# A change to a kernel

A Trainium2 kernel in raw Bass. Each change is traced through the code before it is run; then its result is given, and at the end why.

## The inputs

From the reference program:

~~~python
kernel_name = 'mk_macaron_d1_jaxref_r8_10ee32'
_drawn_inputs = setup_inputs
def setup_inputs(seed: int=0):
    np.random.seed(seed)
    _w = jnp.asarray
    def _L0_attn_setup():
        import jax, jax.numpy as jnp
        import numpy as np
        HEADS = 16
        DIM_HEAD = 64
        B, T, C = (4, 256, 128)
        def apply_rope(x):
            d = x.shape[-1]
            seq_len = x.shape[1]
            inv_freq = 1.0 / 10000.0 ** (jnp.arange(0, d, 2, dtype=jnp.float32) / d)
            pos = jnp.arange(seq_len, dtype=jnp.float32)
            ang = pos[:, None] * inv_freq[None, :]
            sin = jnp.sin(ang)[None]
            cos = jnp.cos(ang)[None]
            x1, x2 = (x[..., 0::2], x[..., 1::2])
            rot = jnp.stack([x1 * cos - x2 * sin, x1 * sin + x2 * cos], axis=-1)
            return rot.reshape(x.shape)
        key = jax.random.key(seed)
        ks = jax.random.split(key, 6)
        inner = HEADS * DIM_HEAD
        w = 0.02
        return {'x': jax.random.normal(ks[0], (B, T, C), dtype=jnp.float32), 'Wq': jax.random.normal(ks[1], (C, inner), dtype=jnp.float32) * w, 'Wk': jax.random.normal(ks[2], (C, inner), dtype=jnp.float32) * w, 'Wv': jax.random.normal(ks[3], (C, inner), dtype=jnp.float32) * w, 'Wo': jax.random.normal(ks[4], (inner, C), dtype=jnp.float32) * w, 'bo': jnp.zeros((C,), dtype=jnp.float32)}
    _L0_attn_in = _L0_attn_setup()
    def _L0_ffn_setup():
        import jax, jax.numpy as jnp
        import numpy as np
        B, S, D = (4, 256, 128)
        E, F = (8, 512)
        key = jax.random.key(seed)
        ks = jax.random.split(key, 5)
        x = jax.random.normal(ks[0], (B, S, D), dtype=jnp.float32)
        switch_w = jax.random.normal(ks[1], (D, E), dtype=jnp.float32) * D ** (-0.5)
        switch_b = jnp.zeros((E,), dtype=jnp.float32)
        w1 = jax.random.normal(ks[2], (E, D, F), dtype=jnp.float32) * D ** (-0.5)
        b1 = jnp.zeros((E, F), dtype=jnp.float32)
        w2 = jax.random.normal(ks[3], (E, F, D), dtype=jnp.float32) * F ** (-0.5)
        b2 = jnp.zeros((E, D), dtype=jnp.float32)
        return {'x': x, 'switch_w': switch_w, 'switch_b': switch_b, 'w1': w1, 'b1': b1, 'w2': w2, 'b2': b2}
    _L0_ffn_in = _L0_ffn_setup()
    _d = {'L0_attn_x': _L0_attn_in['x'], 'L0_attn_Wq': _L0_attn_in['Wq'], 'L0_attn_Wk': _L0_attn_in['Wk'], 'L0_attn_Wv': _L0_attn_in['Wv'], 'L0_attn_Wo': _L0_attn_in['Wo'], 'L0_attn_bo': _L0_attn_in['bo'], 'L0_ffn_switch_w': _L0_ffn_in['switch_w'], 'L0_ffn_switch_b': _L0_ffn_in['switch_b'], 'L0_ffn_w1': _L0_ffn_in['w1'], 'L0_ffn_b1': _L0_ffn_in['b1'], 'L0_ffn_w2': _L0_ffn_in['w2'], 'L0_ffn_b2': _L0_ffn_in['b2']}
    _x0 = _d['L0_attn_x']
    _d['L0_attn_x'] = jax.random.normal(jax.random.fold_in(jax.random.key(seed), 1), (8, 512, 128), dtype=_x0.dtype)
    del _x0
    return _d
def setup_inputs(seed=0):
    import zlib
    import numpy as np
    out = dict(_drawn_inputs(seed))
    spreads = {'L0_attn_bo': (0.0, 0.1),
     'L0_ffn_switch_b': (0.0, 0.1),
     'L0_ffn_b1': (0.0, 0.297),
     'L0_ffn_b2': (0.0, 0.1)}
    factors = {'L0_attn_Wq': 8.0, 'L0_attn_Wk': 8.0, 'L0_attn_Wv': 3.143, 'L0_attn_Wo': 2.935}
    for name, (base, spread) in spreads.items():
        noise = np.random.default_rng([zlib.crc32(name.encode()), seed]).standard_normal(out[name].shape)
        drawn = base * np.exp(spread * noise) if base else spread * noise
        out[name] = jnp.asarray(drawn.astype(out[name].dtype))
    for name, factor in factors.items():
        out[name] = (out[name] * factor).astype(out[name].dtype)
    return out
~~~

## The kernel

This version passes the check below. Parts that the changes do not touch are left out, as marked.

~~~python
from contextlib import ExitStack
import numpy as np
import concourse.bass as bass
from concourse import mybir
B, T, D = 8, 512, 128
TILE = 128
NJ = T // TILE
N = B * T
HEADS, DH = 16, 64
PAIRS = HEADS // 2
EX, F = 8, 512
FC = F // 128
RING = 8
SLOTS = -(-(N // TILE + EX - 1) // RING) * RING
REGION = N + TILE
SPARE = SLOTS - N // TILE
# ... lines 17 to 22 stand in the diff
NG = 2 * len(SUPER)
def macaron_kernel(nc, x, wq, wk, wv, wo, bo, sw, sb_, w1, b1, w2, b2,
                   c_ident, c_mask, c_upper, c_rope, c_small, c_slots, out):
    f32, f32r, bf16, i32 = mybir.dt.float32, mybir.dt.float32r, mybir.dt.bfloat16, mybir.dt.int32
    ALU, ACT, AX = mybir.AluOpType, mybir.ActivationFunctionType, mybir.AxisListType
    ds = bass.ds
    ctx = ExitStack()
    with ctx:
        def sb(name, shape, dt=f32):
            return ctx.enter_context(nc.sbuf_tensor(name, shape, dt))
        def sem(name):
            return ctx.enter_context(nc.semaphore(name))
        region = nc.dram_tensor("routed_rows", [ROWS, ROW], f32).ap()
        x1 = nc.dram_tensor("x_after_ffn1", [N, D], f32).ap()
        ident = sb("ident", [128, 128])
# ... lines 38 to 42 left out
        rope = sb("rope", [128, 4, T])
        small = sb("small", [128, 2, NJ, EX])
        sbias = sb("sbias", [128, NJ, EX])
        slot_c = sb("slot_c", [1, SLOTS + SLOTS * EX + EX * EX + EX * 32])
        tokens = sb("tokens", [128, N // TILE], i32)
        bo_bc = sb("bo_bc", [128, D])
        swt = sb("swt", [128, EX])
        w1s = sb("w1s", [128, 2, EX * F], f32r)
        w2s = sb("w2s", [128, EX, FC, D])
        b1s = sb("b1s", [2, EX * F], f32r)
        b2s = sb("b2s", [2, EX * D], f32r)
# ... lines 54 to 64 stand in the diff
        var = sb("var", [128, NJ])
        rstd = sb("rstd", [128, NJ])
        mhalf = sb("mhalf", [128, NJ])
        xT = sb("xT", [128, T])
# ... lines 69 to 74 left out
        first = sb("first", [128, NJ])
        oh = sb("oh", [128, NJ, EX])
        ohb = sb("ohb", [128, NJ, EX], bf16)
        ohsum = sb("ohsum", [128, EX])
        cum = sb("cum", [128, EX])
# ... lines 80 to 86 stand in the diff
        ends = sb("ends", [1, EX])
# ... lines 88 to 93 left out
        QT = [sb(f"qT{i}", [128, T]) for i in range(2)]
        KT = [sb(f"kT{i}", [128, T]) for i in range(2)]
        cosq, sinq, cosk, sink = [sb(n, [128, T]) for n in ("x_cosq", "x_sinq", "x_cosk", "x_sink")]
        P = [sb(f"P{i}", [128, 512]) for i in range(3)]
        ge, ge2 = [P[i][0:1, 0:SLOTS * EX].rearrange("p (s e) -> p s e", e=EX) for i in range(2)]
        cmp32 = P[2][0:1, 0:EX * 32].rearrange("p (e s) -> p e s", s=32)
        PT = [sb(f"PT{i}", [128, 512]) for i in range(2)]
        V = [sb(f"V{i}", [128, NJ, 128]) for i in range(2)]
        O = [sb(f"O{i}", [128, NJ, 2, DH]) for i in range(2)]
# ... lines 103 to 108 stand in the diff
        flatV = [t[:, :, :].rearrange("p j d -> p (j d)") for t in V]
        flatO = [t[:, :, :, :].rearrange("p j h d -> p (j h d)") for t in O]
        XS = [t[:, 0:ROW] for t in (*QT, *KT, sinq, cosk, *flatV)]
# ... lines 112 to 115 left out
        OUT = [OT[:, 128 * i:128 * i + 128] for i in range(4)]
# ... lines 117 to 137 stand in the diff
            "proj_q", "proj_k", "proj_v", "q_read", "k_read", "v_read", "q_parts", "k_parts", "q_roped", "k_roped")]
        s_S, s_max, s_exp, s_T, s_pt, s_av, s_norm, s_ot, s_ote, s_wo, s_x2, s_bo = [sem("a_" + n) for n in (
            "scores", "max", "exp", "PT", "PT_out", "AV", "norm", "OT", "OT_out", "wo", "x2", "bo")]
        def wait(e, s, v):
            if not isinstance(v, int) or v > 0:
                e.wait_ge(s, v)
        def wait_here(e, s, v):
            wait(e, s, v)
            e.sem_inc(tick, 1)
# ... lines 147 to 150 left out
        for w, dst, k in ((wq, wqk, 0), (wk, wqk, 2), (wv, wvs, 0)):
            for h in range(2):
                cols = slice(512 * h, 512 * h + 512)
                chunks.append((w[:, cols], dst[:, k, cols], dst[:, k + 1, cols]))
# ... lines 155 to 176 stand in the diff
            last.then_inc(done, 1)
        def act_xT(e, n, bankT):
            e.wait_ge(r_t, n + 1)
            wait(e, r_lg, n)
            nc.scalar.activation(xT[:, :], bankT[:, :], ACT.Copy).then_inc(r_xt, 1)
        def pe_logits(e, n, bankL):
            e.wait_ge(r_xt, n + 1)
            for j in range(NJ):
                last = nc.tensor.matmul(bankL[:, EX * j:EX * j + EX], xT[:, 128 * j:128 * j + 128], swt[:, :],
                                        start=True, stop=True)
            last.then_inc(r_lg, 1)
        def dve_route(e, n, bankL):
# ... lines 189 to 205 left out
            V_.tensor_copy(cumb[:, :], cum[:, :]).then_inc(r_oh, 1)
        def act_exp(e, n):
            e.wait_ge(r_d, n + 1)
            nc.scalar.activation(lexp[:, :, :], ldiff[:, :, :], ACT.Exp).then_inc(r_ex, 1)
        def pe_rank(e, n, bankR):
            e.wait_ge(r_oh, n + 1)
            R = bankR[:, 0:NJ * EX]
            nc.tensor.matmul(R, onesb[:, :], cumb[:, :].unsqueeze(1).broadcast_to([128, NJ, EX]), start=True, stop=False)
            for j in range(NJ - 1):
                nc.tensor.matmul(bankR[:, EX * (j + 1):NJ * EX], onesb[:, :],
                                 ohb[:, j:j + 1, :].broadcast_to([128, NJ - 1 - j, EX]), start=False, stop=False)
            nc.tensor.matmul(R, upperb[:, :], ohb[:, :, :], start=False, stop=True).then_inc(r_rk, 1)
# ... lines 218 to 224 stand in the diff
            V_.tensor_tensor(cum[:, :], cum[:, :], ohsum[:, :], ALU.add)
            V_.drain()
            V_.tensor_reduce(posf[:, :], rk[:, :, :], AX.X, ALU.add)
            e.wait_ge(r_ex, n + 1)
# ... lines 229 to 234 left out
            V_.tensor_copy(pos[par][:, :], posf[:, :]).then_inc(r_pos, 1)
        def pool_scatter(e, n, par):
            wait_here(e, r_pos, n + 1)
            for j in range(NJ):
                nc.gpsimd.indirect_dma_start(region, bass.IndirectOffsetOnAxis(ap=pos[par][:, j:j + 1], axis=0),
                                             PL[par][:, j, :], None).then_inc(r_sc[par], 16)
# ... lines 241 to 243 left out
        def dve_table(e, k):
# ... lines 245 to 273 left out
            V_.tensor_tensor(sl_r[:, :], sl_r[:, :], jota, ALU.add)
            V_.tensor_copy(slot_expert[:, :], sl_e[:, :])
            V_.drain()
# ... lines 277 to 283 stand in the diff
                e.dma_start(region[ds(row, TILE), :], pad[:, :]).then_inc(r_pad, 16)
        def stepped(engine, step, lag):
            for j in range(RING):
# ... lines 287 to 292 left out
        def tile_at(j, lo=0):
            return not isinstance(j, int) or lo <= j < SLOTS
        def uses(k, j, ring):
            return j // ring + (k * (SLOTS // ring) + 1)
        def expert_of(engine, j):
            return engine.value_load(slot_expert[0:1, ds(j, 1)], min_val=0, max_val=EX - 1)
        def experts_sp(e, k):
            e.wait_ge(r_pad, 16 * EX * (k + 1))
            if k == 0:
                e.wait_ge(spare_st, 16 * SPARE)
            def step(j, s):
                wait_here(e, e_o, k * SLOTS + j - (RING - 1))
                row = nc.sync.value_load(slot_row[0:1, ds(j, 1)], min_val=0, max_val=ROWS - TILE)
                e.dma_start(XS[s], region[ds(row, TILE), :]).then_inc(e_ld[s], 16)
            stepped(nc.sync, step, 0)
        def experts_pe(e, k):
            J = k * SLOTS
            def tx(j, s):
# ... lines 311 to 318 stand in the diff
                hi, lo = w1s[:, 0, ds(ex * F, F)], w1s[:, 1, ds(ex * F, F)]
# ... lines 320 to 322 left out
                nc.tensor.matmul(bS[s][:, :], onesr[:, :], b1s[:, ds(ex * F, F)], start=False, stop=True).then_inc(e_h, 1)
            def hidden_T(j, s):
                e.wait_ge(e_g, J + j + 1)
                wait(e, e_ge, J + j - 1)
                for c in range(FC):
# ... lines 328 to 335 stand in the diff
                    nc.tensor.matmul(bY[:, 0:D], GT[s % 4][:, 128 * c:128 * c + 128],
# ... lines 337 to 351 stand in the diff
            def split(j, s):
                e.wait_ge(e_tx, J + j + 1)
                wait(e, e_h, J + j - 1)
                nc.vector.tensor_copy(XH[s % 2][:, :], bJ[:, 0:128])
                nc.vector.drain()
                nc.vector.tensor_tensor(XL[s % 2][:, :], bJ[:, 0:128], XH[s % 2][:, :], ALU.subtract).then_inc(e_xs, 1)
            def last(j, s):
# ... lines 359 to 362 left out
                nc.vector.scalar_tensor_tensor(OUT[s % 4], bY[:, 0:D], XS[s][:, GATE:GATE + 1], XS[s][:, XX:XX + D],
                                               ALU.mult, ALU.add).then_inc(e_o, 1)
# ... lines 365 to 406 left out
        def idx(b, p):
            return b * PAIRS + p
# ... lines 409 to 415 stand in the diff
            nc.tensor.matmul(bJ[:, :], W[:, o, :], xTb[:, 1, :], start=False, stop=False)
            nc.tensor.matmul(bJ[:, :], W[:, o + 1, :], xTb[:, 0, :], start=False, stop=True)\
                .then_inc(s_pq if which == "q" else s_pk, 1)
        def pe_proj_v(pair):
            hi, lo = wvs[:, 0, ds(pair * 128, 128)], wvs[:, 1, ds(pair * 128, 128)]
            for j in range(NJ):
                o_, c = bJ[:, 128 * j:128 * j + 128], slice(128 * j, 128 * j + 128)
                nc.tensor.matmul(o_, xTb[:, 0, c], hi, start=True, stop=False)
                nc.tensor.matmul(o_, xTb[:, 0, c], lo, start=False, stop=False)
                last = nc.tensor.matmul(o_, xTb[:, 1, c], hi, start=False, stop=True)
            last.then_inc(s_pv, 1)
        def pe_scores(e, i, par, g):
# ... lines 428 to 433 left out
            S = bS[g % 3]
            for qt, c0, nb in SUPER[g % 3]:
                nc.tensor.matmul(S[:, c0:c0 + 128 * nb], QT[par][h, 128 * qt:128 * qt + 128], KT[par][h, 0:128 * nb],
                                 start=True, stop=False)
                last = nc.tensor.matmul(S[:, c0 + 128 * (nb - 1):c0 + 128 * nb], identb[:, :], maskb[:, :],
                                        start=False, stop=True)
            last.then_inc(s_S, 1)
        def pe_PT(e, i, g):
# ... lines 442 to 445 left out
            for c in range(w):
                last = nc.tensor.transpose(bT[g % 2][:, 128 * c:128 * c + 128], P[g % 3][:, 128 * c:128 * c + 128], ident[:, :])
            last.then_inc(s_T, 1)
        def pe_AV(e, i, par, g):
            G_ = i * NG + g
            e.wait_ge(s_pt, G_ + 1)
            if g == 0:
                e.wait_ge(s_vr, i + 1)
                wait(e, s_norm, i)
            hh = g // 3
            for qt, c0, nb in SUPER[g % 3]:
                u = 4 * hh + qt
                for kb in range(nb):
                    last = nc.tensor.matmul(bO[:, DH * u:DH * u + DH], PT[g % 2][:, c0 + 128 * kb:c0 + 128 * kb + 128],
                                            V[par][:, kb, DH * hh:DH * hh + DH], start=(kb == 0), stop=(kb == nb - 1))
# ... lines 461 to 467 stand in the diff
        def pe_Wo(e, i, pair, batch, final):
            e.wait_ge(s_ote, i + 1)
            first_ = isinstance(pair, int) and pair == 0
            if first_:
                wait(e, s_x2, batch)
            for j in range(NJ):
                last = nc.tensor.matmul(bY[:, 128 * j:128 * j + 128], OT[:, 128 * j:128 * j + 128],
# ... lines 475 to 530 stand in the diff
            pe_proj_v(0)
            pe_scores(e, 0, 0, 0)
# ... lines 533 to 541 stand in the diff
            e.wait_ge(r_oh, B + 8)
            pe_rank(e, B + 7, bJ)
        def dve_max(e, i, par, g):
            e.wait_ge(s_S, i * NG + g + 1)
            for qt, c0, nb in SUPER[g % 3]:
                u = 4 * (g // 3) + qt
                last = nc.vector.tensor_reduce(nmax[par][:, u:u + 1], bS[g % 3][:, c0:c0 + 128 * nb], AX.X, ALU.max, negate=True)
            last.then_inc(s_max, 1)
        swap = [c ^ 1 for c in range(32)]
        def dve_rope(e, n, which):
            done, free, read, parts = (s_pq, s_qt, s_qr, s_qv) if which == "q" else (s_pk, s_kt, s_kr, s_kv)
            C_, S_, o = (cosq, sinq, 0) if which == "q" else (cosk, sink, 2)
            e.wait_ge(done, n + 1)
            wait(e, free, n)
            nc.vector.tensor_tensor(C_[:, :], bJ[:, :], rope[:, o, :], ALU.mult)
            nc.vector.stream_shuffle(S_[:, :], bJ[:, :], mask=swap).then_inc(read, 1)
            e.wait_ge(read, n + 1)
            nc.vector.tensor_tensor(S_[:, :], S_[:, :], rope[:, o + 1, :], ALU.mult).then_inc(parts, 1)
        def dve_x2(e, b1_):
            e.wait_ge(s_wo, b1_ * PAIRS)
            e.wait_ge(s_bo, b1_)
# ... lines 563 to 569 stand in the diff
                nc.vector.reciprocal(rinv[:, :], rsum[par][:, :])
                nc.vector.drain()
                nc.vector.tensor_tensor(O[par][:, :, :, :].rearrange("p j h d -> p h j d"),
                                        bO[:, :].rearrange("p (h j d) -> p h j d", h=2, j=NJ),
                                        rinv[:, :].rearrange("p (h j) -> p h j", h=2).unsqueeze(3).broadcast_to([128, 2, NJ, DH]),
                                        ALU.mult).then_inc(s_norm, 1)
            def body(b, p, s, peeled):
# ... lines 577 to 607 stand in the diff
            def exps(i, par, g):
                G_ = i * NG + g
                e.wait_ge(s_max, G_ + 1)
                wait(e, s_T, G_ - 2)
                for qt, c0, nb in SUPER[g % 3]:
                    u = 4 * (g // 3) + qt
                    last = nc.scalar.activation(P[g % 3][:, c0:c0 + 128 * nb], bS[g % 3][:, c0:c0 + 128 * nb], ACT.Exp,
                                                bias=nmax[par][:, u:u + 1], accum_out=rsum[par][:, u:u + 1])
                last.then_inc(s_exp, 1)
            def pt_out(i, g):
                G_ = i * NG + g
                e.wait_ge(s_T, G_ + 1)
                wait(e, s_av, G_ - 1)
                w = 128 * sum(nb for _, _, nb in SUPER[g % 3])
                nc.scalar.activation(PT[g % 2][:, 0:w], bT[g % 2][:, 0:w], ACT.Copy).then_inc(s_pt, 1)
            def v_out(n, par):
                e.wait_ge(s_pv, n + 1)
                wait(e, s_av, (n - 1) * NG)
                nc.scalar.activation(V[par][:, :, :], bJ[:, :].rearrange("p (j d) -> p j d", j=NJ), ACT.Copy).then_inc(s_vr, 1)
            def ot_out(i):
# ... lines 628 to 654 stand in the diff
            ot_out(B * PAIRS - 1)
            act_xT(e, B + 7, bJ)
            act_exp(e, B + 7)
        def pool_attention(e):
            def add(n, par, which):
                parts, done, dst, C_, S_ = (s_qv, s_qt, QT, cosq, sinq) if which == "q" else (s_kv, s_kt, KT, cosk, sink)
# ... lines 661 to 741 stand in the diff
        @block.scalar
        def _(act):
# ... lines 744 to 749 left out
            def high(c):
                act.wait_ge(raw_ld[c % 2], 16 * (c // 2 + 1))
                nc.scalar.activation(chunks[c][1], raw[c % 2][:, :], ACT.Copy).then_inc(raw_hi, 1)
                if c + 1 >= 2 and c + 1 < NCH:
                    act.wait_ge(raw_lo, c)
                    act.dma_start(raw[(c + 1) % 2][:, :], chunks[c + 1][0]).then_inc(raw_ld[(c + 1) % 2], 16)
            act.wait_ge(w2_ld, 64)
            nc.scalar.activation(bias_hl[:, 0, :], bias_raw[:, :], ACT.Copy).then_inc(bias_hi, 1)
            high(0)
            for b in range(B):
                act_xT(act, b, bJ)
                act_exp(act, b)
                if b < NCH - 1:
                    high(b + 1)
            for c in range(B + 1, NCH):
# ... lines 765 to 773 stand in the diff
            all_meet(act, 3)
        @block.gpsimd
        def _(pool):
# ... lines 777 to 783 left out
            nc.gpsimd.dma_start(identb[:, :], c_ident).then_inc(bias_ld, 16)
# ... lines 785 to 792 left out
                nc.gpsimd.dma_start(b2s[r:r + 1, :].rearrange("o (a c) -> o a c", c=8).bitcast(f32), bias_hl[:, r, 32:40].bitcast(f32)).then_inc(bias_ld, 16)
# ... lines 794 to 811 stand in the diff
            all_meet(pool, 3)
# ... lines 813 to 839 stand in the diff
            all_meet(dve, 2)
            experts_dve(dve, 1)
# ... lines 842 to 854 stand in the diff
            pe.wait_ge(r_tab, 1)
            pe.wait_ge(raw_lo, EX)
# ... lines 857 to 867 stand in the diff
            all_meet(pe, 2)
# ... lines 869 to 872 left out
def _constants():
# ... lines 874 to 880 left out
    rope = np.stack([cos * scale, sin * scale, cos, sin], 1).astype(f)
    e = np.arange(EX, dtype=f)
    small = np.zeros((128, 2, NJ, EX), f)
# ... lines 884 to 913 left out
~~~

## The check

Each version is built for the chip and then run in the instruction-level simulator with its race detector on. The run must end, and the outputs must be finite and agree with the reference within bounds. A version can fail by a data race, a semaphore race, a deadlock, NaN or inf, wrong values, a read of memory that it has not written, or a refusal by the build. The simulator fills memory that was never written with NaN and refuses most reads of bytes that still belong to an earlier tile.

## Change 1, to the kernel above

~~~diff
--- before.py
+++ after.py
@@ -17,6 +17,7 @@
 ROWS = EX * REGION + SPARE * TILE
 XN, XX, GATE, TOK, ROW = 0, D, 2 * D, 2 * D + 1, 2 * D + 2
 NOWHERE = 1 << 20
+NPL = 4
 EPS = 1e-5
 MASKED = -1e30
 SUPER = [[(3, 0, 4)], [(0, 0, 1), (2, 128, 3)], [(1, 0, 2)]]
@@ -54,11 +55,10 @@
         wqk = sb("wqk", [128, 4, HEADS * DH], f32r)
         wvs = sb("wvs", [128, 2, HEADS * DH], f32r)
         wos = sb("wos", [128, PAIRS, D])
-        xnT = sb("xnT", [128, 2, N], f32r)
         raw = [sb(f"raw{i}", [128, 512]) for i in range(2)]
         bias_hl = sb("bias_hl", [128, 2, 40], f32r)
         bias_raw = sb("bias_raw", [128, 40])
-        PL = [sb(f"payload{i}", [128, NJ, ROW]) for i in range(2)]
+        PL = [sb(f"payload{i}", [128, NJ, ROW]) for i in range(NPL)]
         pad = sb("pad", [128, ROW])
         stats = sb("stats", [128, NJ, 6])
         mv = sb("mv", [128, NJ, 2])
@@ -80,7 +80,7 @@
         cumb = sb("cumb", [128, EX], bf16)
         rk = sb("rk", [128, NJ, EX])
         posf = sb("posf", [128, NJ])
-        pos = [sb(f"pos{i}", [128, NJ], i32) for i in range(2)]
+        pos = [sb(f"pos{i}", [128, NJ], i32) for i in range(NPL)]
         cnt = sb("cnt", [1, EX])
         tiles_e = sb("tiles_e", [1, EX])
         tri = sb("tri", [1, EX, EX])
@@ -103,6 +103,7 @@
         OT = sb("OT", [128, T])
         WS = [sb(f"WS{i}", [128, 4, 128], f32r) for i in range(2)]
         xTb = sb("xTb", [128, 2, T], f32r)
+        xTn = sb("xTn", [128, 2, T], f32r)
         nmax = [sb(f"nmax{i}", [128, 8]) for i in range(2)]
         rsum = [sb(f"rsum{i}", [128, 8]) for i in range(2)]
         rinv = sb("rinv", [128, 8])
@@ -117,21 +118,22 @@
         out_tok = [sb(f"out_tok{i}", [128, 1], i32) for i in range(4)]
         bank = [ctx.enter_context(nc.psum_tensor(f"bank{i}", [128, 512], f32)) for i in range(8)]
         bS, bT, bJ, bO, bY = bank[0:3], bank[3:5], bank[5], bank[6], bank[7]
-        c_ld, raw_ld0, raw_ld1, raw_hi, raw_lo = [sem(n) for n in (
-            "consts_loaded", "raw_loaded0", "raw_loaded1", "raw_high", "raw_low")]
+        c_ld, c_ld2, raw_ld0, raw_ld1, raw_hi, raw_lo = [sem(n) for n in (
+            "consts_loaded", "late_consts_loaded", "raw_loaded0", "raw_loaded1", "raw_high", "raw_low")]
         raw_ld = [raw_ld0, raw_ld1]
         prep, bias_hi, bias_lo, bias_ld, w2_ld = [sem(n) for n in (
             "prep", "bias_high", "bias_low", "bias_rows", "w2_loaded")]
         spare_st = sem("spare_rows_stored")
-        x_ld = [sem("x_loaded0"), sem("x_loaded1")]
-        r_sc = [sem("rows_scattered0"), sem("rows_scattered1")]
-        r_var, r_rstd, r_xn, r_t, r_xt, r_lg, r_d, r_ex, r_oh, r_rk, r_pos, r_cnt, r_tab, r_pad = [sem("router_" + n) for n in (
-            "var", "rstd", "normed", "transposed", "xT", "logits", "diff", "exp", "onehot", "rank", "pos", "counts", "table", "padded")]
+        x_ld = [sem(f"x_loaded{i}") for i in range(NPL)]
+        r_sc = [sem(f"rows_scattered{i}") for i in range(NPL)]
+        r_var, r_rstd, r_xn, r_t, r_xt, r_lg, r_d, r_ex, r_oh, r_rk, r_rkr, r_pos, r_cnt, r_tab, r_pad = [sem("router_" + n) for n in (
+            "var", "rstd", "normed", "transposed", "xT", "logits", "diff", "exp", "onehot", "rank", "rank_read", "pos", "counts", "table", "padded")]
         e_ld = [sem(f"tile_loaded{i}") for i in range(RING)]
         e_sc = [sem(f"tile_scattered{i}") for i in range(4)]
         e_tx, e_xs, e_h, e_g, e_gt, e_ge, e_y, e_o = [sem("expert_" + n) for n in (
             "xT", "xsplit", "hidden", "gelu", "hiddenT", "hiddenT_out", "y", "out")]
-        l_t, l_hi, l_lo = [sem("ln_" + n) for n in ("transposed", "high", "low")]
+        l_var, l_rstd, l_xn, l_t, l_hi, l_lo = [sem("ln_" + n) for n in (
+            "var", "rstd", "normed", "transposed", "high", "low")]
         ws_ld = [sem("ws_loaded0"), sem("ws_loaded1")]
         xb_ld, tick, phase = sem("xTb_loaded"), sem("tick"), sem("phase")
         s_pq, s_pk, s_pv, s_qr, s_kr, s_vr, s_qv, s_kv, s_qt, s_kt = [sem("a_" + n) for n in (
@@ -155,22 +157,24 @@
         NCH = len(chunks)
         def xrows(src, b):
             return src.rearrange("(b j p) d -> b p j d", p=TILE, j=NJ)[ds(b, 1)].rearrange("o p j d -> p (o j) d")
-        def pool_rstd(e, m):
-            e.wait_ge(r_var, m + 1)
-            nc.gpsimd.tensor_tensor(rstd[:, :], var[:, :], mhalf[:, :], ALU.pow).then_inc(r_rstd, 1)
-        def dve_norm(e, m, par):
+        for_router, for_attention = (r_var, r_rstd, r_xn), (l_var, l_rstd, l_xn)
+        def pool_rstd(e, m, use):
+            e.wait_ge(use[0], m + 1)
+            nc.gpsimd.tensor_tensor(rstd[:, :], var[:, :], mhalf[:, :], ALU.pow).then_inc(use[1], 1)
+        def dve_stats(par, use):
             for j in range(NJ):
                 nc.vector.bn_stats(stats[:, j, :], PL[par][:, j, XX:XX + D])
             nc.vector.drain()
             for j in range(NJ):
                 nc.vector.bn_aggr(mv[:, j, :], stats[:, j, :])
             nc.vector.drain()
-            nc.vector.tensor_scalar(var[:, :], mv[:, :, 1], EPS, None, ALU.add).then_inc(r_var, 1)
-            e.wait_ge(r_rstd, m + 1)
+            nc.vector.tensor_scalar(var[:, :], mv[:, :, 1], EPS, None, ALU.add).then_inc(use[0], 1)
+        def dve_norm(e, m, par, use):
+            e.wait_ge(use[1], m + 1)
             for j in range(NJ):
                 last = nc.vector.tensor_scalar(PL[par][:, j, XN:XN + D], PL[par][:, j, XX:XX + D],
                                                mv[:, j, 0:1], rstd[:, j:j + 1], ALU.subtract, ALU.mult)
-            last.then_inc(r_xn, 1)
+            last.then_inc(use[2], 1)
         def pe_norm_T(par, bankT, done):
             for j in range(NJ):
                 last = nc.tensor.transpose(bankT[:, 128 * j:128 * j + 128], PL[par][:, j, XN:XN + D], ident[:, :])
@@ -218,7 +222,8 @@
         def dve_position(e, n, b, par, bankR):
             V_ = nc.vector
             e.wait_ge(r_rk, n + 1)
-            V_.tensor_tensor(rk[:, :, :], bankR[:, 0:NJ * EX].rearrange("p (j e) -> p j e", j=NJ), small[:, 1], ALU.add)
+            V_.tensor_tensor(rk[:, :, :], bankR[:, 0:NJ * EX].rearrange("p (j e) -> p j e", j=NJ), small[:, 1], ALU.add)\
+                .then_inc(r_rkr, 1)
             V_.tensor_reduce(ohsum[:, :], oh[:, :, :].rearrange("p j e -> p e j"), AX.X, ALU.add)
             V_.drain()
             V_.tensor_tensor(rk[:, :, :], rk[:, :, :], oh[:, :, :], ALU.mult)
@@ -277,7 +282,7 @@
             V_.tensor_copy(slot_row[:, :], sl_r[:, :]).then_inc(r_tab, 1)
         def sp_pads(e, k, scattered):
             e.wait_ge(r_tab, k + 1)
-            for par in range(2):
+            for par in range(NPL):
                 wait(e, r_sc[par], scattered[par])
             for x_ in range(EX):
                 row = nc.sync.value_load(pad_row[0:1, x_:x_ + 1], min_val=0, max_val=EX * REGION - TILE)
@@ -311,8 +316,7 @@
                 e.wait_ge(e_ld[s], 16 * uses(k, j, RING))
                 wait(e, e_xs, J + j)
                 nc.tensor.transpose(bJ[:, 0:128], XS[s][:, XN:XN + D], ident[:, :]).then_inc(e_tx, 1)
-            def hidden(j, s):
-                ex = expert_of(nc.tensor, j)
+            def hidden(j, s, ex):
                 e.wait_ge(e_xs, J + j + 1)
                 wait(e, e_g, J + j - 1)
                 s = s % 2
@@ -328,8 +332,7 @@
                     last = nc.tensor.transpose(bT[s % 2][:, 128 * c:128 * c + 128], G[s % 4][:, 128 * c:128 * c + 128],
                                                ident[:, :])
                 last.then_inc(e_gt, 1)
-            def down(j, s):
-                ex = expert_of(nc.tensor, j)
+            def down(j, s, ex):
                 e.wait_ge(e_ge, J + j + 1)
                 wait(e, e_o, J + j)
                 for c in range(FC):
@@ -337,15 +340,21 @@
                                      w2s[:, ds(ex, 1), c, :].rearrange("p o d -> p (o d)"), start=(c == 0), stop=False)
                 nc.tensor.matmul(bY[:, 0:D], onesr[:, :], b2s[:, ds(ex * D, D)], start=False, stop=True).then_inc(e_y, 1)
             tx(0, 0)
+            ahead = {}
             def step(j, s):
+                ex = expert_of(nc.tensor, j) if s == 0 and tile_at(j) else ahead.get("hidden")
                 if not isinstance(j, int) or j + 1 < SLOTS:
                     tx(j + 1, (s + 1) % RING)
                 if tile_at(j):
-                    hidden(j, s)
+                    hidden(j, s, ex)
+                if s < RING - 1 and tile_at(j + 1):
+                    ahead["hidden"] = expert_of(nc.tensor, j + 1)
+                if tile_at(j - 2):
+                    ex = expert_of(nc.tensor, j - 2)
                 if tile_at(j - 1):
                     hidden_T(j - 1, (s - 1) % RING)
                 if tile_at(j - 2):
-                    down(j - 2, (s - 2) % RING)
+                    down(j - 2, (s - 2) % RING, ex)
             stepped(nc.tensor, step, 2)
         def experts_dve(e, k):
             J = k * SLOTS
@@ -409,7 +418,7 @@
         def pe_proj(e, n, which, par, xbatch):
             if which == "q":
                 e.wait_ge(ws_ld[par], (n - par) * 8 + 16)
-                e.wait_ge(xb_ld, xbatch * 16)
+                e.wait_ge(xb_ld, (xbatch + 1) * 16)
             o = 0 if which == "q" else 2
             W = WS[par]
             nc.tensor.matmul(bJ[:, :], W[:, o, :], xTb[:, 0, :], start=True, stop=False)
@@ -461,7 +470,6 @@
             last.then_inc(s_av, 1)
         def pe_OT(e, i, par):
             e.wait_ge(s_norm, i + 1)
-            e.wait_ge(s_vr, i + 2)
             for j in range(NJ):
                 last = nc.tensor.transpose(bJ[:, 128 * j:128 * j + 128], O[par][:, j, :, :].rearrange("p h d -> p (h d)"), ident[:, :])
             last.then_inc(s_ot, 1)
@@ -475,56 +483,71 @@
                                         wos[:, ds(pair, 1), :].rearrange("p o d -> p (o d)"),
                                         start=(first_ and j == 0), stop=final, skip_group_check=True)
             last.then_inc(s_wo, 1)
+        def pe_prepare(e, m):
+            e.wait_ge(l_xn, m + 1)
+            pe_norm_T(1, bJ, l_t)
         def pe_attention(e):
             def body(b, p, s, peeled):
                 i = idx(b, p)
                 n = i + 1
                 par, npar = s, 1 - s
-                started = not (isinstance(b, int) and peeled and s == 0)
-                after = peeled and not isinstance(b, int)
+                first = isinstance(b, int) and peeled and s == 0
+                router = peeled and s == 1 and not isinstance(b, int)
                 pe_scores(e, i, par, 2)
                 pe_PT(e, i, 0)
-                if started:
-                    pe_OT(e, i - 1, npar)
+                if peeled and s == 1:
+                    e.wait_ge(l_lo, b + 2)
+                elif first:
+                    e.wait_ge(s_vr, 1)
+                else:
+                    e.wait_ge(s_ote, i)
+                pe_proj(e, n, "q", npar, b + (p + 1) // PAIRS)
                 pe_scores(e, i, par, 3)
                 pe_PT(e, i, 1)
                 pe_AV(e, i, par, 0)
-                if started:
-                    if s == 0:
-                        if after:
-                            pe_Wo(e, i - 1, PAIRS - 1, b, True)
-                        else:
-                            pe_Wo(e, i - 1, p - 1, b, False)
-                    else:
-                        pe_Wo(e, i - 1, 0 if peeled else p - 1, b, False)
-                if after and s == 1:
-                    pe_rank(e, b + 7, bJ)
-                    e.wait_ge(r_pos, b + 8)
-                pe_proj(e, n, "q", npar, (b + (p + 1) // PAIRS) + 1)
+                e.wait_ge(s_qr, n + 1)
+                pe_proj(e, n, "k", npar, None)
                 pe_scores(e, i, par, 4)
                 pe_PT(e, i, 2)
                 pe_AV(e, i, par, 1)
-                e.wait_ge(s_qr, n + 1)
-                pe_proj(e, n, "k", npar, None)
+                e.wait_ge(s_kr, n + 1)
+                pe_proj_v((p + 1) % PAIRS)
                 pe_scores(e, i, par, 5)
+                if not first:
+                    e.wait_ge(s_vr, n + 1)
+                    pe_OT(e, i - 1, npar)
                 pe_PT(e, i, 3)
                 pe_AV(e, i, par, 2)
-                e.wait_ge(s_kr, n + 1)
-                if after and s == 0:
-                    e.wait_ge(r_xn, 8 + 8 + b)
+                if router:
+                    e.wait_ge(r_xn, b + 8)
+                    e.wait_ge(s_ote, i)
                     pe_norm_T(0, bJ, r_t)
                 pe_scores(e, n, npar, 0)
                 pe_PT(e, i, 4)
                 pe_AV(e, i, par, 3)
-                if after and s == 0:
+                if router:
                     pe_logits(e, b + 7, bJ)
-                    e.wait_ge(r_oh, b + 8)
+                if peeled and s == 0:
+                    if not first:
+                        e.wait_ge(s_ote, i)
+                    else:
+                        e.wait_ge(s_vr, n + 1)
+                    pe_prepare(e, b + 1)
                 pe_scores(e, n, npar, 1)
                 pe_PT(e, i, 5)
                 pe_AV(e, i, par, 4)
-                pe_proj_v((p + 1) % PAIRS)
+                if not first:
+                    if peeled and s == 0:
+                        pe_Wo(e, i - 1, PAIRS - 1, b, True)
+                    else:
+                        pe_Wo(e, i - 1, 0 if peeled else p - 1, b, False)
                 pe_AV(e, i, par, 5)
-            pe_proj(e, 0, "q", 0, 1)
+                if router:
+                    pe_rank(e, b + 7, bJ)
+                    wait_here(e, r_rkr, b + 8)
+            pe_prepare(e, 0)
+            e.wait_ge(l_lo, 1)
+            pe_proj(e, 0, "q", 0, 0)
             e.wait_ge(s_qr, 1)
             pe_proj(e, 0, "k", 0, None)
             e.wait_ge(s_kr, 1)
@@ -533,9 +556,10 @@
             pe_scores(e, 0, 0, 1)
             attention(nc.tensor, body)
             i = B * PAIRS - 1
+            e.wait_ge(s_ote, i)
             pe_OT(e, i, 1)
             pe_Wo(e, i, PAIRS - 1, B, True)
-            e.wait_ge(r_xn, 8 + 8 + B)
+            e.wait_ge(r_xn, 8 + B)
             e.wait_ge(s_ote, i + 1)
             pe_norm_T(0, bJ, r_t)
             pe_logits(e, B + 7, bJ)
@@ -563,7 +587,10 @@
             x_ = PL[0][:, :, XX:XX + D]
             nc.vector.tensor_tensor(x_, bY[:, :].rearrange("p (j d) -> p j d", j=NJ), x_, ALU.add).then_inc(s_x2, 1)
             nc.vector.drain()
-            dve_norm(e, 15 + b1_, 0)
+            dve_stats(0, for_router)
+        def dve_low(e, m):
+            e.wait_ge(l_hi, m + 1)
+            nc.vector.tensor_tensor(xTn[:, 1, :], bJ[:, :], xTn[:, 0, :], ALU.subtract).then_inc(l_lo, 1)
         def dve_attention(e):
             def norm(i, par):
                 e.wait_ge(s_av, i * NG + NG)
@@ -577,31 +604,43 @@
                 i = idx(b, p)
                 n = i + 1
                 par, npar = s, 1 - s
-                after = peeled and not isinstance(b, int)
-                if after and s == 1:
-                    dve_max(e, i, par, 2)
-                    dve_max(e, i, par, 3)
-                    dve_position(e, b + 7, b - 1, 0, bJ)
-                else:
-                    dve_max(e, i, par, 2)
-                    dve_max(e, i, par, 3)
+                prepare = peeled and s == 0
+                router = peeled and s == 1 and not isinstance(b, int)
+                dve_max(e, i, par, 2)
                 dve_rope(e, n, "q")
+                dve_max(e, i, par, 3)
+                dve_rope(e, n, "k")
+                if prepare:
+                    e.wait_ge(x_ld[1], (b + 2) * 16 + 32)
+                    dve_stats(1, for_attention)
+                if router:
+                    dve_x2(e, b)
                 dve_max(e, i, par, 4)
-                dve_rope(e, n, "k")
-                if after and s == 0:
-                    dve_x2(e, b)
+                if prepare:
+                    dve_norm(e, b + 1, 1, for_attention)
+                if router:
+                    dve_norm(e, b + 7, 0, for_router)
                 dve_max(e, i, par, 5)
                 dve_max(e, n, npar, 0)
-                if after and s == 0:
+                if prepare:
+                    dve_low(e, b + 1)
+                dve_max(e, n, npar, 1)
+                if router:
                     dve_route(e, b + 7, bJ)
-                dve_max(e, n, npar, 1)
                 norm(i, par)
+                if router:
+                    dve_position(e, b + 7, b - 1, 0, bJ)
+            e.wait_ge(x_ld[1], 48)
+            dve_stats(1, for_attention)
+            dve_norm(e, 0, 1, for_attention)
+            dve_low(e, 0)
             dve_rope(e, 0, "q")
             dve_rope(e, 0, "k")
             dve_max(e, 0, 0, 0)
             dve_max(e, 0, 0, 1)
             attention(nc.vector, body)
             dve_x2(e, B)
+            dve_norm(e, B + 7, 0, for_router)
             dve_route(e, B + 7, bJ)
             dve_position(e, B + 7, B - 1, 0, bJ)
         def act_attention(e):
@@ -628,27 +667,33 @@
                 e.wait_ge(s_ot, i + 1)
                 wait(e, s_wo, i)
                 nc.scalar.activation(OT[:, :], bJ[:, :], ACT.Copy).then_inc(s_ote, 1)
+            def high_(m):
+                e.wait_ge(l_t, m + 1)
+                wait(e, xb_ld, m * 16)
+                nc.scalar.activation(xTn[:, 0, :], bJ[:, :], ACT.Copy).then_inc(l_hi, 1)
             def body(b, p, s, peeled):
                 i = idx(b, p)
                 n = i + 1
                 par, npar = s, 1 - s
-                started = not (isinstance(b, int) and peeled and s == 0)
-                after = peeled and not isinstance(b, int)
-                exps(i, par, 1)
-                pt_out(i, 0)
-                if started:
-                    ot_out(i - 1)
-                for g in range(1, NG):
+                first = isinstance(b, int) and peeled and s == 0
+                router = peeled and s == 1 and not isinstance(b, int)
+                for g in range(NG):
                     if g < NG - 1:
                         exps(i, par, g + 1)
                     else:
                         exps(n, npar, 0)
+                    if g == 4 and router:
+                        act_xT(e, b + 7, bJ)
                     pt_out(i, g)
-                    if after and s == 0 and g == 3:
-                        act_xT(e, b + 7, bJ)
-                    if after and s == 1 and g == 1:
-                        act_exp(e, b + 7)
-                v_out(n, npar)
+                    if g == 2:
+                        v_out(n, npar)
+                    if g == 3 and not first:
+                        ot_out(i - 1)
+                    if g == 4 and peeled and s == 0:
+                        high_(b + 1)
+                if router:
+                    act_exp(e, b + 7)
+            high_(0)
             v_out(0, 0)
             exps(0, 0, 0)
             attention(nc.scalar, body)
@@ -661,81 +706,88 @@
                 e.wait_ge(parts, n + 1)
                 wait(e, s_S, (n - 1) * NG)
                 nc.gpsimd.tensor_tensor(dst[par][:, :], C_[:, :], S_[:, :], ALU.add).then_inc(done, 1)
+            def bias(b):
+                e.wait_ge(x_ld[0], b * 16 + 48)
+                for j in range(NJ):
+                    last = nc.gpsimd.tensor_tensor(PL[0][:, j, XX:XX + D], PL[0][:, j, XX:XX + D], bo_bc[:, :], ALU.add)
+                last.then_inc(s_bo, 1)
             def body(b, p, s, peeled):
                 i = idx(b, p)
+                router = peeled and s == 1 and not isinstance(b, int)
                 add(i + 1, 1 - s, "q")
                 add(i + 1, 1 - s, "k")
-                if peeled and s == 0 and not isinstance(b, int):
-                    pool_rstd(e, b + 15)
-                if peeled and s == 1:
+                if peeled and s == 0:
+                    pool_rstd(e, b + 1, for_attention)
                     if not isinstance(b, int):
-                        pool_scatter(e, b + 7, 0)
-                    e.wait_ge(x_ld[0], 16 * (8 + 1) + b * 16)
-                    for j in range(NJ):
-                        last = nc.gpsimd.tensor_tensor(PL[0][:, j, XX:XX + D], PL[0][:, j, XX:XX + D], bo_bc[:, :], ALU.add)
-                    last.then_inc(s_bo, 1)
+                        bias(b - 1)
+                if router:
+                    pool_rstd(e, b + 7, for_router)
+                    pool_scatter(e, b + 7, 0)
+            pool_rstd(e, 0, for_attention)
             add(0, 0, "q")
             add(0, 0, "k")
             attention(nc.gpsimd, body)
-            pool_rstd(e, B + 15)
+            bias(B - 1)
+            pool_rstd(e, B + 7, for_router)
             pool_scatter(e, B + 7, 0)
         def sp_attention(e):
             def load_w(n, par, pair):
                 wait_here(e, s_pk, n - 1)
                 e.dma_start(WS[par][:, :, :].bitcast(f32), wqk[:, :, ds(pair * 128, 128)].bitcast(f32)).then_inc(ws_ld[par], 16)
-            def load_x(b):
-                e.dma_start(xTb[:, :, :].bitcast(f32), xnT[:, :, ds(b * T, T)].bitcast(f32)).then_inc(xb_ld, 16)
-            e.wait_ge(l_hi, B)
-            e.wait_ge(l_lo, B)
+            def next_x(m):
+                wait_here(e, s_pv, m * PAIRS)
+                wait_here(e, l_lo, m + 1)
+                e.dma_start(xTb[:, :, :].bitcast(f32), xTn[:, :, :].bitcast(f32)).then_inc(xb_ld, 16)
+            def tokens_of(m, batch):
+                wait_here(e, l_t, m)
+                e.dma_start(PL[1][:, :, XX:XX + D], xrows(x1, batch)).then_inc(x_ld[1], 16)
+            tokens_of(0, 0)
             load_w(0, 0, 0)
             load_w(1, 1, 1)
-            load_x(0)
-            def payload(b):
-                wait_here(e, r_sc[0], 64 * 4 + b * 64)
+            next_x(0)
+            def residual(b):
+                wait_here(e, r_sc[0], b * 64 + 128)
                 e.dma_start(PL[0][:, :, XX:XX + D], xrows(x1, b)).then_inc(x_ld[0], 16)
             def batch(b):
-                for s in range(2):
-                    load_w(idx(b, s + 2), s, s + 2)
-                payload(b)
-                with nc.sync.Fori(1, PAIRS // 2 - 1) as k:
+                tokens_of(b + 1, (b + 1) % B)
+                with nc.sync.Fori(0, PAIRS // 2 - 1) as k:
                     for s in range(2):
                         load_w(idx(b, k * 2 + s + 2), s, k * 2 + s + 2)
+                residual(b)
                 for s in range(2):
                     load_w(idx(b, PAIRS + s), s, s)
-                wait_here(e, s_pv, b * PAIRS + PAIRS)
+                next_x(b + 1)
             batch(0)
             with nc.sync.Fori(1, B) as b:
-                load_x(b)
                 batch(b)
-            load_x(0)
         block = ctx.enter_context(nc.Block())
         @block.sync
         def _(sp):
-            for dst, src in ((ident, c_ident), (rope, c_rope), (small, c_small)):
+            def tokens_in(b):
+                par = b % NPL
+                if b >= NPL:
+                    sp.wait_ge(r_sc[par], 64 * (b // NPL))
+                sp.dma_start(PL[par][:, :, XX:XX + D], xrows(x, b)).then_inc(x_ld[par], 16)
+            tokens_in(0)
+            for dst, src in ((ident, c_ident), (small, c_small), (swt, sw),
+                             (sbias, sb_.rearrange("(o j e) -> o j e", o=1, j=1).broadcast_to([128, NJ, EX]))):
                 sp.dma_start(dst[:], src).then_inc(c_ld, 16)
-            sp.dma_start(slot_c[:, :], c_slots).then_inc(c_ld, 16)
-            sp.dma_start(swt[:, :], sw).then_inc(c_ld, 16)
-            sp.dma_start(bo_bc[:, :], bo.rearrange("(o d) -> o d", o=1).broadcast_to([128, D])).then_inc(c_ld, 16)
-            sp.dma_start(sbias[:, :, :], sb_.rearrange("(o j e) -> o j e", o=1, j=1).broadcast_to([128, NJ, EX])).then_inc(c_ld, 16)
-            for b in range(B):
-                par = b % 2
-                if b >= 2:
-                    sp.wait_ge(r_sc[par], 64 * (b // 2))
-                sp.dma_start(PL[par][:, :, XX:XX + D], xrows(x, b)).then_inc(x_ld[par], 16)
+            for b in range(1, NPL):
+                tokens_in(b)
+            for dst, src in ((slot_c, c_slots), (bo_bc, bo.rearrange("(o d) -> o d", o=1).broadcast_to([128, D])),
+                             (rope, c_rope)):
+                sp.dma_start(dst[:], src).then_inc(c_ld2, 16)
+            for b in range(NPL, B):
+                tokens_in(b)
             sp.wait_ge(prep, 1)
             for s_ in range(SPARE):
                 r0 = EX * REGION + s_ * TILE
                 sp.dma_start(region[r0:r0 + TILE, :], pad[:, :]).then_inc(spare_st, 16)
-            sp_pads(sp, 0, [256, 256])
+            sp_pads(sp, 0, [128] * NPL)
             experts_sp(sp, 0)
             all_meet(sp, 1)
-            for b in range(B):
-                par = b % 2
-                if b >= 2:
-                    sp.wait_ge(l_t, b - 1)
-                sp.dma_start(PL[par][:, :, XX:XX + D], xrows(x1, b)).then_inc(x_ld[par], 16)
             sp_attention(sp)
-            sp_pads(sp, 1, [64 * 4 + 64 * B, 256])
+            sp_pads(sp, 1, [128 + 64 * B, 128, 128, 128])
             all_meet(sp, 2)
             experts_sp(sp, 1)
             all_meet(sp, 3)
@@ -765,9 +817,6 @@
                 high(c)
             experts_act(act, 0)
             all_meet(act, 1)
-            for b in range(B):
-                act.wait_ge(l_t, b + 1)
-                nc.scalar.activation(xnT[:, 0, b * T:(b + 1) * T], bT[b % 2][:, :], ACT.Copy).then_inc(l_hi, 1)
             act_attention(act)
             all_meet(act, 2)
             experts_act(act, 1)
@@ -794,18 +843,17 @@
             def low(c):
                 pool.wait_ge(raw_hi, c + 1)
                 nc.gpsimd.tensor_tensor(chunks[c][2], raw[c % 2][:, :], chunks[c][1], ALU.subtract).then_inc(raw_lo, 1)
-            pool_rstd(pool, 0)
+            pool_rstd(pool, 0, for_router)
             for b in range(B):
                 if b + 1 < B:
-                    pool_rstd(pool, b + 1)
+                    pool_rstd(pool, b + 1, for_router)
                 low(b)
-                pool_scatter(pool, b, b % 2)
+                pool_scatter(pool, b, b % NPL)
             for c in range(B, NCH):
                 low(c)
             experts_pool(pool, 0, x1)
             all_meet(pool, 1)
-            for b in range(B):
-                pool_rstd(pool, B + b)
+            pool.wait_ge(c_ld2, 48)
             pool_attention(pool)
             all_meet(pool, 2)
             experts_pool(pool, 1, out)
@@ -813,27 +861,26 @@
         @block.vector
         def _(dve):
             nc.vector.memset(cum[:, :], 0.0)
-            dve.wait_ge(c_ld, 112)
+            dve.wait_ge(c_ld, 64)
             dve.wait_ge(prep, 1)
             dve.wait_ge(x_ld[0], 16)
-            dve_norm(dve, 0, 0)
+            dve_stats(0, for_router)
+            dve_norm(dve, 0, 0, for_router)
             for b in range(B):
                 if b + 1 < B:
-                    dve.wait_ge(x_ld[(b + 1) % 2], 16 * ((b + 1) // 2 + 1))
-                    dve_norm(dve, b + 1, (b + 1) % 2)
+                    par = (b + 1) % NPL
+                    dve.wait_ge(x_ld[par], 16 * ((b + 1) // NPL + 1))
+                    dve_stats(par, for_router)
                 dve_route(dve, b, bY)
-                dve_position(dve, b, b, b % 2, bO)
+                if b + 1 < B:
+                    dve_norm(dve, b + 1, par, for_router)
+                dve_position(dve, b, b, b % NPL, bO)
+            dve.wait_ge(c_ld2, 48)
             dve.drain()
             dve_table(dve, 0)
             experts_dve(dve, 0)
             all_meet(dve, 1)
             nc.vector.memset(cum[:, :], 0.0)
-            for b in range(B):
-                dve.wait_ge(x_ld[b % 2], 16 * (4 + b // 2 + 1))
-                dve_norm(dve, B + b, b % 2)
-                dve.wait_ge(l_hi, b + 1)
-                nc.vector.tensor_tensor(xnT[:, 1, b * T:(b + 1) * T], bT[b % 2][:, :], xnT[:, 0, b * T:(b + 1) * T],
-                                        ALU.subtract).then_inc(l_lo, 1)
             dve_attention(dve)
             dve.drain()
             dve_table(dve, 1)
@@ -842,13 +889,13 @@
             all_meet(dve, 3)
         @block.tensor
         def _(pe):
-            pe.wait_ge(c_ld, 112)
+            pe.wait_ge(c_ld, 64)
             pe.wait_ge(bias_ld, 112)
             pe.wait_ge(prep, 1)
             for b in range(B):
                 pe.wait_ge(r_xn, b + 1)
                 wait(pe, r_xt, b)
-                pe_norm_T(b % 2, bJ, r_t)
+                pe_norm_T(b % NPL, bJ, r_t)
                 pe_logits(pe, b, bY)
                 pe_rank(pe, b, bO)
             pe_counts(pe, 0)
@@ -857,11 +904,6 @@
             pe.wait_ge(w2_ld, 64)
             experts_pe(pe, 0)
             all_meet(pe, 1)
-            for b in range(B):
-                pe.wait_ge(r_xn, B + b + 1)
-                wait(pe, l_lo, b - 1)
-                pe_norm_T(b % 2, bT[b % 2], l_t)
-            pe.wait_ge(l_lo, B)
             pe.wait_ge(raw_lo, NCH)
             pe_attention(pe)
             pe_counts(pe, 1)
~~~

### Trace

1. Inventory, in diff order.
- `NPL = 4`; `PL`, `pos`, `x_ld`, `r_sc` go from two to four. `xnT` is removed and `xTn` [128,2,T] is added.
- New semaphores: `c_ld2`, `r_rkr`, `l_var`, `l_rstd`, `l_xn`.
- `dve_norm` is split into `dve_stats` and `dve_norm`, each taking a `use` triple.
- `dve_position` increments `r_rkr`. `sp_pads` loops over NPL.
- Expert PE: `ex` is loaded earlier through `ahead`.
- `pe_proj` waits `(xbatch + 1) * 16`; `pe_OT` loses its `s_vr` wait.
- `pe_attention`, `dve_attention`, `act_attention`, `pool_attention` and `sp_attention` are reordered. LayerNorm preparation is now per batch through `bJ`.
- The sync, scalar, gpsimd, vector and tensor blocks get new constant loads and rotation, and lose the old eight-batch preparation.

2. Space. `xnT` was 2·4096·4 = 32768 bytes per partition. Added are two payloads of 4·258·4 = 4128 each, 4096 for `xTn`, and 32 for `pos`. Use falls by about 20 KiB, and no new PSUM is taken.

3. Constants. `c_ld` receives four DMAs, 64, and both DVE and PE wait 64. `slot_c`, `bo_bc` and `rope` give `c_ld2` 48; DVE waits 48 before `dve_table`, and Pool waits 48 before attention. PE needs `ident` and `swt`, both in the first four. The printed lines cover every printed reader.

4. Router phase one. Batch 4 reuses `PL[0]`: SP waits `r_sc[0]` 64 and the load brings `x_ld[0]` to 32. DVE at b=3 waits 16·(4//4+1) = 32. Batch 7 uses slot 3 and waits 32. DVE order is stats(1), route(0), norm(1), position(0), stats(2). Does stats(2) overwrite `var` or `mv` too early? Norm(1) waits `r_rstd` 2, so Pool has read `var`, and norm's reads of `mv` precede stats(2)'s `bn_aggr` in DVE's queue with a `drain` between. Pool's rstd(1) comes before low(0) and scatter(0), so norm(1) cannot be held by a scatter that needs position(0). That closes.

5. Expert PE. For s=0 the index is loaded afresh; s=1..7 take `ahead["hidden"]` loaded one step before. In the tail, step(SLOTS, 0) skips hidden, and step itself loads the index of j-2 for down. Each index matches its tile, including after the loop edge.

6. `PL[1]`, attention. Phase one leaves `x_ld[1]` at 32. `tokens_of(0, 0)` gives 48, which DVE awaits. `tokens_of(1, 1)` waits `l_t` 1 and gives 64; DVE in batch 0 waits (0+2)·16+32 = 64. At b=7 it waits 176, and nine loads on top of 32 give 176. Matching.

7. `xTn` and `xTb`. `high_(m)` waits `xb_ld` 16m, so the copy of the previous batch has left `xTn`. `next_x(m)` waits `s_pv` 8m and `l_lo` m+1. `pe_proj` for batch m waits 16(m+1); the last projection, n=64, wants 144, and next_x(8) is the ninth. Ordered by completion counts, as the Trainium skill's page "DMA: Bandwidth & Descriptors" requires of dependent DMAs.

8. `PL[0]`. `residual(b)` waits `r_sc[0]` 64b+128: 128 for b=0, 192 for b=1, the latter given by scatter(8). `bias(b)` waits 16b+48. The final pads wait 128+512 = 640, from 2+8 scatters of 64. These agree.

9. `bJ` on PE, start of attention. prepare(0), `l_lo` 1, projections of n=0 with `s_qr` and `s_kr` waits. Body i=0 is `first`: waits `s_vr` 1, projects q(1), k(1), v(1), skips `pe_OT`, then waits `s_vr` 2 and runs prepare(1). ACT's v_out(1) stands at g=2, before `high_(1)` at g=4, so the wait can be met. DVE reaches stats, norm and low in the same order as PE asks.

10. Body i=1 is peeled with s=1: waits `l_lo` 2, projects n=2, waits `s_vr` 3, then `pe_OT(e, i - 1, npar)` for index 0. ACT's body 1 at g=3 runs `ot_out(0)`, whose copy ends `.then_inc(s_ote, 1)`. This makes `s_ote` 1. Later `pe_Wo(e, 0, ...)` waits `s_ote` 1, which is met.

11. Body i=2 (p=2, s=0, not peeled) takes the branch `else: e.wait_ge(s_ote, i)`, standing before `pe_proj(e, n, "q", ...)`. The value wanted is 2. Can a second increment exist by then? The only printed increment of `s_ote` is in `ot_out`. `ot_out(1)` waits `s_ot` 2. `s_ot` is raised only by `pe_OT`; call one was index 0, and call two, index 1, stands in this same body 2 after `pe_scores(e, i, par, 5)`. It is behind the wait in PE's own stream. The instruction order cannot let it pass, since the wait is a sequencer stop.

12. Is the count perhaps shifted by one through an earlier `pe_OT`? Body 0 has `if not first:` around it, and ACT has `if g == 3 and not first`. No other call comes before. The other waits confirm the numbering: after OT(i-1) in the same body, `e.wait_ge(s_ote, i)` stands before `pe_norm_T` and `pe_prepare`, and after the loop `e.wait_ge(s_ote, i)` with i=63 follows OT(62), count 63. There i is reachable because the OT is already issued; at the top of a body the count can be at most i-1. The driver `attention` is left out, yet `idx(b, p)` and the scores' counts `i * NG + g` require consecutive i from 0.

13. Remaining engines. ACT in body 2 runs on until it lacks further PE work, such as `s_pv` 4 for v_out(3); DVE waits `s_pq` 4 for q(3); SP waits `s_pk` or `s_pv`. None of them can raise `s_ote`. All stall behind PE.

14. Other places after this. `rstd` and `var` shared by both uses are serialised, since each norm waits its own rstd before the next stats on DVE. `pe_rank` in a router body is followed by `wait_here(e, r_rkr, b + 8)`, 9 for b=1, which matches position(8). The router part is never reached.

15. Weighing. No race or unwritten read was found in phase one, the first expert pass, or bodies 0 and 1. The wait for `s_ote` 2 at the top of body 2 is certain on every schedule: its producer depends on a later PE instruction. The forecast is a hang with PE stopped there.

Verdict before the run: it deadlocks (chance of passing: 3 in 100).

### Result

The version deadlocked.

~~~text
DeadlockException: Deadlock detected!
simulate(): machine quiescent with 5 timeline(s) still parked — deadlock:
  Core 0: PE waits for ACT, ACT waits for PE.
  The program has branches, so an instruction said to be still to come may never run.
  Core 0: PE is stuck at I-10890 (FusedRegOps, just before kernel.py:424): a_OT_out (Sem184) is 1 and must be >= 2. ACT I-1790 (Activation, kernel.py:669) would add 1, but comes 17 instructions after I-1762, where ACT is stuck; 6 more instructions would add to it.
  Core 0: ACT is stuck at I-1762 (EventSemaphore, just before kernel.py:661): a_PT (Sem179) is 13 and must be >= 14. PE I-7221 (Matmult, kernel.py:456) adds 1 on each pass of its loop, and PE is stuck in that loop at I-10890; 35 more instructions would add to it.
  Core 0: DVE is stuck at I-3874 (RegisterAlu, just before kernel.py:580): a_proj_q (Sem166) is 3 and must be >= 4. PE I-7231 (Matmult, kernel.py:426) would add 1, but comes 4 instructions after I-10890, where PE is stuck; 5 more instructions would add to it.
  Core 0: PL is stuck at I-2749 (RegisterAlu, just before kernel.py:708): a_q_parts (Sem172) is 3 and must be >= 4. DVE I-3879 (TensorTensor, kernel.py:583) would add 1, but comes 3 instructions after I-3874, where DVE is stuck; 5 more instructions would add to it.
  Core 0: SP is stuck at I-680 (EventSemaphore, just before kernel.py:736): a_proj_k (Sem167) is 3 and must be >= 4. PE I-7257 (Matmult, kernel.py:426) would add 1, but comes 22 instructions after I-10890, where PE is stuck; 5 more instructions would add to it.
~~~

## Trying a fix

Steps 11 and 12 found it: PE is stuck with a_OT_out at 1, needing 2, at the top of body 2. The wait before the q projection must ask for `i - 1`, the copy of the transpose that the previous body left in `bJ`.

~~~diff
--- before.py
+++ after.py
@@ -501,5 +501,5 @@
                     e.wait_ge(s_vr, 1)
                 else:
-                    e.wait_ge(s_ote, i)
+                    e.wait_ge(s_ote, i - 1)
                 pe_proj(e, n, "q", npar, b + (p + 1) // PAIRS)
                 pe_scores(e, i, par, 3)
~~~

Body i - 1 issued transpose i - 2, whose copy makes `s_ote` i - 1, so the wait is reachable and still protects `bJ`. After a router body, `r_rkr` already covers the later rank result. The other `s_ote` waits follow their transpose and stay. Router bodies, reached now for the first time, may hide a second fault, though their printed counts agree for b = 1 and b = 7. Chance of passing: 84 in 100.

The patched version passed the check.

The run confirms that bodies past 2, the router bodies and the drain complete, with correct values and no race reported; the patched version was not run on a chip. The patch cures the fault. It gives up nothing of the reordering and adds no order: the lower count is exactly the copy that must leave `bJ`. No other printed wait has the slip. The run did not test the change's hunks singly.

## Why change 1 failed

A wait can be met only if no increment that it needs depends on an instruction that stands after it in the waiting engine's own stream. The code decides the case: `ot_out(i - 1)` needs `pe_OT(e, i - 1, npar)`, which now stands later in the same PE body. Before the change that call came first, and `pe_Wo` of pair i - 1 waited for `s_ote` i ahead of the q projection, so the same count was both reachable and protective. A chip would be harmed too: the Trainium skill's page "Debugging Trainium Hangs" lists an unsatisfiable set of semaphore waits as a cause of hangs.

The trace in hindsight. Steps 11 and 12 decided it. One detail is false: step 13 has ACT run on until it lacks work "such as `s_pv` 4 for v_out(3)". ACT stops earlier, in `pt_out(2, 1)`, which waits for `s_T` 14, before `v_out` at g=2. Of the two waits that step 13 offers for SP, it is the one on `s_pk`. Step 12 relied on the left-out `attention` for consecutive i, and step 5's loop edge on the left-out lines of `stepped`. The trace named no second fault, and the patched version showed none.

To carry over. When a software-pipelined PE body moves a producing call such as `pe_OT` later, recount every wait that now precedes it in the same body: no increment that the wait asks for may depend on a call that stands after it on the same engine. Counting bodies by hand, here 0, 1 and 2, shows where it breaks; to show that it holds, every variant of the body, router bodies included, has to be counted.
